# A change to a kernel

A Trainium2 kernel in raw Bass. Each change is traced through the code before it is run; then its result is given, and at the end why.

## The inputs

The reference program's inputs, by name, type and shape:

~~~text
L0_attn_query: float32 [1, 4096, 256]
L0_attn_Wq: float32 [256, 256]
L0_attn_bq: float32 [256]
L0_attn_Wk: float32 [256, 256]
L0_attn_bk: float32 [256]
L0_attn_Wv: float32 [256, 256]
L0_attn_bv: float32 [256]
L0_attn_Wo: float32 [256, 256]
L0_attn_bo: float32 [256]
L0_attn_gq: float32 [256]
L0_attn_betaq: float32 [256]
L0_attn_gk: float32 [256]
L0_attn_betak: float32 [256]
L0_attn_gv: float32 [256]
L0_attn_betav: float32 [256]
L0_attn_go: float32 [256]
L0_attn_betao: float32 [256]
L0_attn_scale: float32 []
L0_ffn_scale: float32 [256]
L0_ffn_centroids: float32 [8, 256]
L0_ffn_up_w: float32 [8, 256, 1024]
L0_ffn_down_w: float32 [8, 512, 256]
~~~

## The kernel

This version passes the check below. Parts that the changes do not touch are left out, as marked.

~~~python
from contextlib import ExitStack
import concourse.bass as bass
from concourse import mybir
ALU = mybir.AluOpType
ACT = mybir.ActivationFunctionType
AX = mybir.AxisListType
F32 = mybir.dt.float32
F32R = mybir.dt.float32r
BF16 = mybir.dt.bfloat16
I32 = mybir.dt.int32
U16 = mybir.dt.uint16
P = 128
N = 4096
D = 256
DC = D // P
NT = N // P
E = 8
HID = 512
HC = HID // P
ST = NT + E - 1
RING = 6
CH = 4
CT = CH * P
NCH = NT // CH
YW = 3 * D + E
ROWA = 2 * D + 2
RA = 12
LN_EPS = 1e-5
RMS_EPS = 1e-6
# ... lines 30 to 36 stand in the diff
    with ExitStack() as ctx:
        sem = lambda name: ctx.enter_context(nc.semaphore(name))
        block_arena = [(nc.sbuf_base + 63) // 64 * 64]
        def place(name, shape, dt, at=None):
            size = 4 if dt in (F32, F32R, I32) else 2
            for n in shape[1:]:
                size *= n
            size = (size + 31) // 32 * 32
            if at is None:
                at = block_arena[0]
                block_arena[0] += size
            return nc.alloc_sbuf_tensor_at(name, shape, dt, offset=at), at
        up_raw, at_up = place("up_raw", [P, E, DC, 2 * HID], F32)
        up_lo, _ = place("up_lo", [P, E, DC, 2 * HID], F32R, at=at_up)
        down_sb, at_down = place("down_sb", [P, E, HC, D], F32)
        v_sp, _ = place("v_sp", [P, NT, D], BF16, at=at_down)
        q_t, _ = place("q_t", [P, NCH, DC, CT], BF16, at=at_down + 2 * NT * D)
        w_raw, _ = place("w_raw", [P, 4, DC, D + 1], F32, at=at_down)
        w_ctr, _ = place("w_ctr", [P, 4, DC, D], F32, at=at_down + 8448)
        ctr, _ = place("ctr", [P, DC, D], F32, at=at_down + 16896)
        up_hi, at_hi = place("up_hi", [P, E, DC, 2 * HID], F32R)
        xs, _ = place("xs", [P, NT, D], F32, at=at_hi)
        q_sp, _ = place("q_sp", [P, RING, D], BF16, at=at_hi + 32768)
        k_sp, _ = place("k_sp", [P, RING, D], BF16, at=at_hi + 32768 + 2 * RING * D)
# ... lines 61 to 68 left out
        wo_hi, _ = place("wo_hi", [P, DC, D], F32R)
        wo_lo, _ = place("wo_lo", [P, DC, D], F32R)
        thr, at_thr = place("thr", [P, 4 * D], F32)
        b_row, at_brow = place("b_row", [P, 4 * D], BF16)
        b_pick, _ = place("b_pick", [P, P], BF16)
# ... lines 74 to 79 left out
        fs_row, _ = place("fs_row", [P, D], F32)
        cst, _ = place("cst", [P, C_END], BF16)
        ident16, _ = place("ident16", [P, P], BF16)
        ones16, _ = place("ones16", [P, P], BF16)
        at_w_end = block_arena[0]
        xn, at_xn = zip(*[place(f"xn{k}", [P, D + 2], F32) for k in range(4)])
        ident, _ = place("ident", [P, P], F32)
        mean_w, _ = place("mean_w", [P, P], F32, at=at_small + 4096)
        ones32, _ = place("ones32", [P, P], F32)
        zeros16, _ = place("zeros16", [P, CT], BF16, at=at_set)
        vec_raw, _ = place("vec_raw", [NV, P], F32, at=at_set + 1024)
        vc, _ = place("vc", [P, NV], F32)
        cen_raw, _ = place("cen_raw", [E, D], F32, at=at_set + 2048)
        cen_fs, _ = place("cen_fs", [E, D + 1], F32, at=at_set + 3072)
        fs_e, _ = place("fs_e", [E, D], F32, at=at_set + 4160)
        cen_t, _ = place("cen_t", [P, DC, E], F32, at=at_set + 5184)
        beta8, _ = place("beta8", [8, P], F32, at=at_set + 5248)
        sgn8, _ = place("sgn8", [8, P], BF16, at=at_set + 5760)
        lim8, _ = place("lim8", [8, 4, P], F32, at=at_set + 6016)
# ... lines 99 to 105 stand in the diff
        inv_var, _ = place("inv_var", [P, NT], F32)
        var_in, _ = place("var_in", [P, NT, 2], F32)
        inv_std, _ = place("inv_std", [P, NT, 2], F32)
        pv, _ = place("pv", [P, 2, 4], F32)
        nmr, _ = place("nmr", [P, NT], F32)
        ss, _ = place("ss", [P, NT, 4], F32)
        rs, _ = place("rs", [P, NT, 4], F32)
        ny, _ = place("ny", [P, E], F32)
        dots, _ = place("dots", [P, NT, E + 1], F32, at=at_small + 6912)
        ra, _ = place("ra", [P, NT, E], F32, at=at_xh[0])
        rb, _ = place("rb", [P, NT, E], F32, at=at_xh[1])
        hot, _ = place("hot", [P, NT, E], F32, at=at_xl[0])
        hot16, _ = place("hot16", [P, NT, E], BF16, at=at_small + 4608)
        eidx, _ = place("eidx", [P, E], F32)
        lev, _ = place("lev", [P, NT], F32)
        rt, _ = place("rt", [P, 4, NT], F32)
        r8, _ = place("r8", [P, 6, E], F32)
        col_no, _ = place("col_no", [P, P], F32)
        tile_base, _ = place("tile_base", [P, NT], F32)
        row_no, _ = place("row_no", [P, 1], F32)
        tile_no, _ = place("tile_no", [P, ST], F32)
        tcmp, _ = place("tcmp", [1, ST, E], F32, at=at_small + 5632)
        tex, _ = place("tex", [1, ST], F32)
        expert, _ = place("expert", [1, ST], I32)
        slot_id, _ = place("slot_id", [P, ST], I32)
        pool_passed, dve_passed = sem("pool_passed"), sem("dve_passed")
        sc16, _ = place("sc16", [P, D], BF16)
        sv_row, _ = place("sv_row", [P, D], F32, at=at_sq[0])
        m_f, _ = place("m_f", [P, D], F32, at=at_xl[1])
        m_hi, _ = place("m_hi", [P, D], BF16, at=at_sq[1])
        m_lo, _ = place("m_lo", [P, D], BF16, at=at_sq[1] + 2 * D)
        neg16, _ = place("neg16", [P, 2], BF16)
        thr2, _ = place("thr2", [P, 2], F32)
# ... lines 139 to 146 left out
        high_hot, _ = place("high_hot", [P, HT, ST], BF16, at=at_brow)
        assert 2 * HT * ST <= 6 * D and 4 * HT * ST <= 12 * D
        assert at_high[1] + 4 * HT * ST <= block_arena[0]
        slot_f, _ = place("slot_f", [P, ST], F32)
        over = [at_w]
        def over_weights(name, n, shape, dt=F32):
            made = []
# ... lines 154 to 165 left out
        bank = [ctx.enter_context(nc.psum_tensor(f"bank{k}", [P, 512], F32)) for k in range(8)]
        rows_a = nc.dram_tensor("rows_a", (N, ROWA), F32, kind="Internal").ap()
        lim_rows = nc.dram_tensor("lim_rows", (8, P), F32, kind="Internal").ap()
# ... lines 169 to 175 left out
        sum_rows = cst[:, C_SUM:C_END]
        ld_w = [sem(f"ld_w{p}") for p in range(4)]
        ld_c, ld_t, ld_b, x_loaded = sem("ld_c"), sem("ld_t"), sem("ld_b"), sem("x_loaded")
        x_copied, up_loaded, down_loaded = sem("x_copied"), sem("up_loaded"), sem("down_loaded")
        consts_set = sem("consts_set")
        vec_turned, w_turned, vec_kept, bias_mean = sem("vec_turned"), sem("w_turned"), sem("vec_kept"), sem("bias_mean")
        cols_made, sgn_rows, w_based, ctr_made, w_high = (sem("cols_made"), sem("sgn_rows"), sem("w_based"),
                                                         sem("ctr_made"), sem("w_high"))
        thr_kept, b_kept, cen_summed, w_split = sem("thr_kept"), sem("b_kept"), sem("cen_summed"), sem("w_split")
        ld_f, cen_scaled, cen_turned, cen_kept = sem("ld_f"), sem("cen_scaled"), sem("cen_turned"), sem("cen_kept")
        ld_eye, ld_vec, ld_beta, x_first = sem("ld_eye"), sem("ld_vec"), sem("ld_beta"), sem("x_first")
# ... lines 187 to 194 stand in the diff
        group_n, aggr_done, norm_n, sq_done = sem("group_n"), sem("aggr_done"), sem("norm_n"), sem("sq_done")
        out_n, neg_made, rows_clear = sem("out_n"), sem("neg_made"), sem("rows_clear")
        stats_done, rstd_done, xn_done, rms_put = sem("stats_done"), sem("rstd_done"), sem("xn_done"), sem("rms_put")
        xt_done, hi_done, lo_done = sem("xt_done"), sem("hi_done"), sem("lo_done")
        row_put = [sem(f"row_put{k}") for k in range(4)]
        qk_done, v_done, squared, rs_done = sem("qk_done"), sem("v_done"), sem("squared"), sem("rs_done")
        spiked, dots_done, var_n, st_n = sem("spiked"), sem("dots_done"), sem("var_n"), sem("st_n")
        ms_n = sem("ms_n")
        inv_n, nx_done, table_read = sem("inv_n"), sem("nx_done"), sem("table_read")
        sums_done, qt_done, qt_kept = sem("sums_done"), sem("qt_done"), sem("qt_kept")
        hot_done, ranks_done, pos_done, slot_hot, slots_summed, slots_made = (
            sem("hot_done"), sem("ranks_done"), sem("pos_done"), sem("slot_hot"), sem("slots_summed"), sem("slots_made"))
        m_done, cvec_done, sv_done = sem("m_done"), sem("cvec_done"), sem("sv_done")
        at_done, at_spiked, wo_done, wo_sq, wo_rs, s_made = (sem("at_done"), sem("at_spiked"), sem("wo_done"),
                                                            sem("wo_sq"), sem("wo_rs"), sem("s_made"))
        s_put = [sem(f"s_put{k}") for k in range(2)]
        got_a, got_s = ([sem(f"{name}{k}") for k in range(4)] for name in ("got_a", "got_s"))
        sent = [sem(f"sent{k}") for k in range(4)]
        ext_done, ext_kept, up_done, gate_done, act_done = (sem("ext_done"), sem("ext_kept"), sem("up_done"),
                                                          sem("gate_done"), sem("act_done"))
        up_high, up_ready, ext_high = sem("up_high"), sem("up_ready"), sem("ext_high")
        hid_high, d_high, d_low = sem("hid_high"), sem("d_high"), sem("d_low")
        eht_done, eht_kept, down_done, z_done, g_done, sg_done, o_done = (
            sem("eht_done"), sem("eht_kept"), sem("down_done"), sem("z_done"), sem("g_done"), sem("sg_done"), sem("o_done"))
        def after(eng, s, count):
            if not isinstance(count, int) or count > 0:
                eng.wait_ge(s, count)
        def tile_of(buffer, t):
            return buffer[:, bass.ds(t, 1), :].rearrange("p a n -> p (a n)")
        def chain(eng, s):
            count = [0]
            def step(ins):
                count[0] += 1
                ins.then_inc(s, 1)
                eng.wait_ge(s, count[0])
            return step
        block = ctx.enter_context(nc.Block())
        @block.sync
        def _(sp):
# ... lines 234 to 243 left out
            sp.dma_start(cst[:, :].bitcast(U16), consts).then_inc(ld_t, 16)
            def load_group(g):
                sp.wait_ge(x_loaded, 16 * g)
# ... lines 247 to 268 left out
                if c:
                    sp.wait_ge(s_made, CH * c)
                    sp.dma_start(rows_s[(c - 1) * CT:c * CT, :].rearrange("(t p) n -> p t n", p=P),
                                 s_out[(c - 1) % 2][:, :, :]).then_inc(s_put[(c - 1) % 2], 16)
# ... lines 273 to 280 stand in the diff
            pe.wait_ge(eye_kept, 1)
            pe.wait_ge(sgn_made, 1)
            for n in range(8):
                last = pe.matmul(bank[6 + n // 4][:, n % 4 * P:(n % 4 + 1) * P], ident16[0:8, n:n + 1].broadcast_to([8, P]),
# ... lines 285 to 307 left out
            def sums():
                pe.wait_ge(vec_kept, 1)
                pe.wait_ge(consts_set, 4)
                pe.matmul(bank[6][:, 8:16], mean_w[:, :], vc[:, B_:B_ + 8], start=True, stop=True)
                pe.wait_ge(sq_cen, 1)
                for c in range(DC):
                    last = pe.matmul(bank[6][:, 0:E], ones32[:, :], small[:, 64 + E * c:64 + E * c + E],
# ... lines 315 to 326 stand in the diff
                t, s = k + RA * i, k % 2
                pe.wait_ge(xn_done, t + 1)
                if k == 0:
                    pe.wait_ge(vec_kept, 1)
                    pe.wait_ge(cols_set, 2)
                after(pe, lo_done, t)
# ... lines 333 to 335 left out
            def project(k, i):
# ... lines 337 to 340 left out
                for to, c0, c1, done in ((qk_bank[k % 3], 0, 2 * D, qk_done), (v_bank[s], 2 * D, YW, v_done)):
                    if done is qk_done:
                        if k >= 3:
                            pe.wait_ge(spiked, 3 * (t - 2))
                    else:
                        if k == 0:
# ... lines 347 to 349 left out
                            pe.wait_ge(fs_kept, 1)
                        after(pe, dots_done, t - 1)
                    for n, (left, right) in enumerate(((x_hi, w_hi), (x_hi, w_lo), (x_lo, w_hi))):
                        for c in range(DC):
                            last = pe.matmul(to[:, 0:c1 - c0], left[s][:, c, :], right[:, c, c0:c1],
                                             start=(n == 0 and c == 0), stop=(n == 2 and c == DC - 1))
                    last.then_inc(done, 1)
# ... lines 357 to 363 stand in the diff
                pe.wait_ge(spiked, 3 * (t + 1))
                after(pe, qt_kept, t)
                for c in range(DC):
                    last = pe.transpose(qt_bank[:, 64 * c:64 * c + 64].bitcast(BF16),
# ... lines 368 to 373 left out
                pe.matmul(bank[6][:, D:2 * D], pick[:, bass.ds(4 * t, P)], tile_of(v_sp, t),
                          start=False, stop=False, skip_group_check=True).then_inc(sums_done, 1)
            def step_a(k, i):
                if k < NT:
                    transpose_x(k, i)
                if 0 <= k - 1 < NT:
# ... lines 380 to 385 stand in the diff
                                 ident[0:NV, FS_ + c:FS_ + c + 1].broadcast_to([NV, P]), vec_raw[:, :], start=True, stop=True)
            last.then_inc(fs_rows, 1)
            turn_centroids()
            centre(1, bank[2])
            step_a(0, 0)
            pe.wait_ge(cen_kept, 1)
            centre(2, bank[3])
            step_a(1, 0)
# ... lines 394 to 400 stand in the diff
                    step_a(k, i)
            def attend_near(c, h):
                ps, hs = bank[h], slice(h * P, (h + 1) * P)
                if c == 0:
                    pe.wait_ge(lo_done, NT)
                    after(pe, spiked, 3 * (NT - 1) * h)
# ... lines 407 to 416 left out
            def attend_sums(c, h):
                ps, hs = bank[h], slice(h * P, (h + 1) * P)
                pe.matmul(ps[:, :], sc16[:, hs], blk_tab[:, c * CT:(c + 1) * CT], start=False, stop=False)
                for part in (m_hi, m_lo):
                    last = pe.matmul(ps[:, :], part[:, hs], q_t[:, c, h, :], start=False,
                                     stop=(part is m_lo))
                last.then_inc(at_done, 1)
            def attend(c):
                for h in range(DC):
                    attend_near(c, h)
                    attend_sums(c, h)
# ... lines 428 to 438 stand in the diff
                    after(pe, s_made, CH * (c - 2) + 2 * pair + 2)
                    for n in range(2):
                        tl = 2 * pair + n
# ... lines 442 to 450 left out
            pe.matmul(bank[7][:, 0:D], sum_rows, sc16[:, :], start=True, stop=True).then_inc(sv_done, 1)
            pe.wait_ge(m_done, 2)
            pe.wait_ge(neg_made, 1)
# ... lines 454 to 551 left out
        def _(act):
            act.dma_start(vec_raw[:, :], vectors).then_inc(ld_vec, 16)
            act.dma_start(ident[:, :], eye).then_inc(ld_eye, 16)
            act.dma_start(beta8[:, :], vectors[BETA_:BETA_ + 8, :]).then_inc(ld_beta, 16)
            act.dma_start(cen_raw[:, :], centroids).then_inc(ld_c, 16)
            act.dma_start(fs_e[:, :], vectors[FS_:FS_ + DC, :].rearrange("a b -> (a b)").unsqueeze(0)
                          .broadcast_to([E, D])).then_inc(ld_f, 16)
            act.wait_ge(consts_set, 2)
# ... lines 560 to 566 stand in the diff
                    act.wait_ge(x_loaded, 16 * (k // 4 + RA // 4 * i + 1))
                if k >= 4:
                    act.wait_ge(xt_done, t - 3)
                    act.wait_ge(sq_done, t - 3)
                    act.wait_ge(row_put[k % 4], 16 * (k // 4 + RA // 4 * i))
                act.activation(xn[k % 4][:, 0:D], tile_of(xs, t), ACT.Identity, bias=nmr[:, bass.ds(t, 1)],
                               scale=inv_std[:, bass.ds(t, 1), 0:1].rearrange("p a b -> p (a b)")).then_inc(xn_done, 1)
            def base(p):
# ... lines 575 to 588 left out
            act.activation(fs_row[:, :], bank[5][:, 0:D], ACT.Copy).then_inc(fs_kept, 1)
            normalize(0, 0)
            act.wait_ge(cen_kept, 1)
            act.activation(w_hi[:, :, 3 * D:YW], cen_t[:, :, :], ACT.Copy).then_inc(w_high, 1)
# ... lines 593 to 599 stand in the diff
                    act.wait_ge(xt_done, t + 1)
                    act.activation(x_hi[s][:, :, :], xt_bank[:, 0:D].rearrange("p (c n) -> p c n", c=DC),
                                   ACT.Copy).then_inc(hi_done, 1)
                if k + 1 < NT:
                    normalize(k + 1, i)
                if k >= 1:
                    u, su = t - 1, (k - 1) % 2
                    act.wait_ge(qk_done, u + 1)
                    if k == 1:
                        act.wait_ge(table_read, 1)
                    for n in range(3):
                        if n == 2:
                            act.wait_ge(v_done, u + 1)
                        after(act, squared, 3 * (u - 1) + n + 1)
                        src = qk_bank[(k - 1) % 3][:, n * D:(n + 1) * D] if n < 2 else v_bank[su][:, 0:D]
                        act.activation(junk[n][:, :], src, ACT.Square,
                                       accum_out=tile_of(ss, u)[:, n:n + 1]).then_inc(squared, 1)
                    act.wait_ge(sq_done, u + 1)
                    after(act, nx_done, u)
                    act.activation(junk[3][:, :], sq[su][:, :], ACT.Square,
                                   accum_out=tile_of(dots, u)[:, E:E + 1]).then_inc(nx_done, 1)
            step_a(0, 0)
# ... lines 622 to 634 stand in the diff
                for pair in range(2):
                    act.wait_ge(wo_done, 2 * c + pair + 1)
                    for n in range(2):
                        m = 2 * pair + n
                        after(act, wo_sq, CH * (c - 1) + m + 1)
                        act.activation(junk[m][:, :], bank[2 + 2 * s + pair][:, n * D:(n + 1) * D], ACT.Square,
                                       accum_out=ss_out(c, m)).then_inc(wo_sq, 1)
            def ss_out(c, n):
                return ss[:, bass.ds(c * CH + n, 1), 3:4].rearrange("p a b -> p (a b)")
            def high_parts(e):
                for half in range(DC):
                    if e == E - 1:
# ... lines 647 to 656 stand in the diff
                if c == 3:
                    act.wait_ge(pos_done, 2)
                if c < NCH - 3:
                    high_parts(c + 2)
            def turned_high(k, i):
# ... lines 662 to 664 left out
                act.activation(e_xh[k % 2][:, :, :], bank[7][:, 0:D].rearrange("p (c n) -> p c n", c=DC),
                               ACT.Copy).then_inc(ext_high, 1)
# ... lines 667 to 669 left out
            def step_c(k, i):
# ... lines 671 to 675 left out
                if 0 <= k - 1 < ST:
# ... lines 677 to 679 left out
                    act.activation(d_hi[:, :, :], down_sb[:, bass.ds(e, 1), :, :].rearrange("p a c n -> p (a c) n"),
                                   ACT.Copy).then_inc(d_high, 1)
# ... lines 682 to 702 left out
        def _(dve):
            V = nc.vector
            step = chain(dve, dve_n)
            V.memset(zeros16[:, :], 0.0).then_inc(consts_set, 1)
            step(V.memset(ctr[:, :, :], 1.0 / D))
            for m, val in ((ones16, 1.0), (ones32, 1.0), (mean_w, 1.0 / D)):
                V.memset(m[:, :], val).then_inc(consts_set, 1)
            dve.wait_ge(ld_eye, 16)
            V.tensor_copy(ident16[:, :], ident[:, :]).then_inc(eye_kept, 1)
            dve.wait_ge(ld_vec, 16)
            gain8 = vec_raw[G_:G_ + 8, :]
            V.tensor_scalar(sgn8[:, :], gain8, 0.0, 2.0, ALU.is_ge, ALU.mult).then_inc(sgn_made, 1)
            for c in range(DC):
                last = V.tensor_tensor(ctr[:, c, c * P:(c + 1) * P], ctr[:, c, c * P:(c + 1) * P], ident[:, :], ALU.subtract)
            step(last)
            dve.wait_ge(vec_turned, 1)
            V.tensor_copy(vc[:, :], bank[4][:, 0:NV]).then_inc(vec_kept, 1)
            dve.wait_ge(vec_kept, 1)
# ... lines 721 to 754 stand in the diff
                V.tensor_tensor(x_lo[s][:, :, :], xt_bank[:, 0:D].rearrange("p (c n) -> p c n", c=DC),
                                x_hi[s][:, :, :].bitcast(F32), ALU.subtract).then_inc(lo_done, 1)
            def centred(p):
                dve.wait_ge(sgn_rows, p // 2 + 1)
                V.scalar_tensor_tensor(w_ctr[:, p, :, :],
                                       bank[6 + p // 2][:, p % 2 * D:(p % 2 + 1) * D].unsqueeze(1).broadcast_to([P, DC, D]),
                                       -1.0, ctr[:, :, :], ALU.add, ALU.mult).then_inc(ctr_made, 1)
            def weights_low(p, source):
                dve.wait_ge(w_high, p + 1 if p < 1 else p + 2)
                hi, lo = (w[:, :, p * D:(p + 1) * D] if p < 3 else o[:, :, :] for w, o in ((w_hi, wo_hi), (w_lo, wo_lo)))
                V.scalar_tensor_tensor(lo, source[:, :].rearrange("p (c n) -> p c n", c=DC), 1.0 if p < 3 else -1.0,
                                       hi.bitcast(F32), ALU.mult, ALU.subtract).then_inc(w_split, 1)
            centred(0)
# ... lines 768 to 781 stand in the diff
            V.tensor_tensor(small[:, 64:80], small[:, 48:64], small[:, 48:64], ALU.mult).then_inc(sq_cen, 1)
            weights_low(0, bank[1])
# ... lines 784 to 826 stand in the diff
                if k == 0 and n == 2:
                    dve.wait_ge(thr_kept, 16)
                r = tile_of(rs, t)
                source = qk_bank[k % 3][:, n * D:(n + 1) * D] if n < 2 else v_bank[s][:, 0:D]
                into = (q_sp[:, k % RING, :], k_sp[:, k % RING, :], tile_of(v_sp, t))[n]
                V.scalar_tensor_tensor(into, source,
                                       r[:, n:n + 1], thr[:, n * D:(n + 1) * D], ALU.mult, ALU.is_ge).then_inc(spiked, 1)
            def keep_dots(k, i):
                V.tensor_copy(tile_of(dots, k + RA * i)[:, 0:E], v_bank[k % 2][:, D:D + E]).then_inc(dots_done, 1)
            def keep_qt(k, i):
                t = k + RA * i
                dve.wait_ge(qt_done, t + 1)
# ... lines 839 to 881 stand in the diff
            dve.wait_ge(nx_done, NT)
            step(V.tensor_copy(sv_row[:, :], bank[7][:, 0:D]))
            step(V.scalar_tensor_tensor(m_f[:, :], bank[6][:, 0:D], 2.0, sv_row[:, :], ALU.mult, ALU.subtract))
            step(V.tensor_tensor(m_f[:, :].rearrange("p (c n) -> p c n", c=DC),
                                 m_f[:, :].rearrange("p (c n) -> p c n", c=DC),
                                 head.unsqueeze(1).broadcast_to([P, DC, P]), ALU.mult))
            step(V.tensor_copy(m_hi[:, :], m_f[:, :]))
            V.tensor_tensor(m_lo[:, :], m_f[:, :], m_hi[:, :], ALU.subtract).then_inc(m_done, 1)
# ... lines 890 to 895 left out
            dve.wait_ge(tables_made, 6)
# ... lines 897 to 900 left out
            def attention_spikes(k, i):
                c, s = k + 2 * i, k % 2
                after(dve, wo_done, 2 * (c - 1))
                for h in range(DC):
                    dve.wait_ge(at_done, DC * c + h + 1)
                    V.tensor_scalar(a_sp[s][:, h, :], bank[h][:, :], scale, thr2[:, h:h + 1], ALU.mult,
                                    ALU.is_ge).then_inc(at_spiked, 1)
# ... lines 908 to 1006 left out
            def step_c(k, i):
# ... lines 1008 to 1016 left out
                if 0 <= k - 1 < ST:
# ... lines 1018 to 1021 left out
                    V.tensor_tensor(e_hl[1 - b][:, :, :], bank[6][:, :].rearrange("p (c n) -> p c n", c=HC),
                                    e_hh[1 - b][:, :, :].bitcast(F32), ALU.subtract).then_inc(eht_kept, 1)
                if 0 <= k - 2 < ST:
# ... lines 1025 to 1029 left out
                    V.tensor_tensor(o[:, :], e_z[b][:, :], row_s[(k - 2) % 4][:, :], ALU.mult).then_inc(sg_done, 1)
                    dve.wait_ge(sg_done, s - 1)
                    V.tensor_tensor(o[:, :], o[:, :], row_a[(k - 2) % 4][:, D + 2:2 * D + 2], ALU.add).then_inc(o_done, 1)
                if k < ST:
                    dve.wait_ge(gate_done, s + 1)
                    dve.wait_ge(up_done, 2 * s + 2)
                    V.scalar_tensor_tensor(e_h[b][:, :], bank[0][:, :], row_a[k % 4][:, D + 1:D + 2], e_h[b][:, :],
                                           ALU.mult, ALU.mult).then_inc(act_done, 1)
# ... lines 1038 to 1045 left out
        def _(pool):
            G = nc.gpsimd
            step = chain(pool, pool_n)
            def held(s, count):
                after(pool, s, count)
                pool.sem_inc(pool_passed, 1)
            G.memset(eps3[:, :], D * LN_EPS)
            step(G.memset(half_neg[:, :, :], -0.5))
# ... lines 1054 to 1085 stand in the diff
                held(rs_done, t - 1)
                G.tensor_tensor(pv[:, s, 0:3], tile_of(ss, t)[:, 0:3], eps3[:, :], ALU.add).then_inc(norm_n, 1)
                held(norm_n, t + 1)
                halves = half_neg[:, :, :].rearrange("p a b -> p (a b)")[:, 0:3]
                G.tensor_tensor(tile_of(rs, t)[:, 0:3], pv[:, s, 0:3], halves, ALU.pow).then_inc(rs_done, 1)
            def scaled(k, i):
                t = k + 4 * i
# ... lines 1093 to 1122 stand in the diff
                    of = lambda buffer: buffer[:, bass.ds(c * CH + 2 * pair, 2), 3:4].rearrange("p a b -> p (a b)")
                    held(wo_sq, CH * c + 2 * pair + 2)
                    held(wo_rs, 2 * c + pair - 1)
                    G.tensor_tensor(pv[:, pair, 0:2], of(ss), eps3[:, 0:2], ALU.add).then_inc(out_n, 1)
                    held(out_n, 2 * c + pair + 1)
                    G.tensor_tensor(of(rs), pv[:, pair, 0:2], half_neg[:, 0, :], ALU.pow).then_inc(wo_rs, 1)
            def gather_a(s):
                after(pool, o_done, s - 3)
                G.indirect_dma_start(row_a[s % 4][:, :], None, rows_a,
                                     bass.IndirectOffsetOnAxis(ap=slot_id[:, s:s + 1], axis=0),
                                     bounds_check=N - 1, oob_is_err=False).then_inc(got_a[s % 4], 16)
            def gather_s(s):
                G.indirect_dma_start(row_s[s % 4][:, :], None, rows_s,
                                     bass.IndirectOffsetOnAxis(ap=slot_id[:, s:s + 1], axis=0),
                                     bounds_check=N - 1, oob_is_err=False).then_inc(got_s[s % 4], 16)
# ... lines 1138 to 1210 left out
    return bits(consts), bits(blocks.transpose(1, 0, 2, 3).reshape(P, N)), np.eye(P, dtype=np.float32)
# ... lines 1212 to 1230 left out
~~~

## The check

Each version is built for the chip and then run in the instruction-level simulator with its race detector on. The run must end, and the outputs must be finite and agree with the reference within bounds. A version can fail by a data race, a semaphore race, a deadlock, NaN or inf, wrong values, a read of memory that it has not written, or a refusal by the build. The simulator fills memory that was never written with NaN and refuses most reads of bytes that still belong to an earlier tile.

## Change 1, to the kernel above

~~~diff
--- before.py
+++ after.py
@@ -30,7 +30,14 @@
 G_, B_, BETA_, FS_, SCALE_ = 0, 8, 16, 24, 26
 NV = 27
 C_NEAR, C_TRI, C_PICK, C_SCAN, C_HEAD, C_SUM, C_END = 0, 384, 640, 896, 1024, 1152, 1280
-WARM = 6
+WARM = 8
+QUADS = 12
+GROUPS = QUADS // 2 + (NT - QUADS) // 4
+def group_of(t):
+    first = t // 2 * 2 if t < QUADS else t // 4 * 4
+    return (first // 2 if t < QUADS else first // 4 + 3), first, 2 if t < QUADS else 4
+STATS_AT = {0: (4,), 1: (5,), 2: (6,), 3: (7,), 4: (8,), 5: (9,), 6: (10,), 7: (11, 12), 8: (13, 14),
+            **{k: (k + 6,) for k in range(9, NT - 6)}}
 UP_AT = {7 * u // 4: u for u in range(2 * E)}
 DOWN_FREED = {1: (4,), 3: (5,), 5: (0, 6), 7: (1, 2, 3, 7)}
 def build(nc, x, wq, wk, wv, wo, vectors, centroids, up_w, down_w, consts, blocks, eye, out):
@@ -99,7 +106,7 @@
         small, _ = place("small", [P, 128], F32)
         b16, _ = place("b16", [P, 24], BF16)
         eps3, _ = place("eps3", [P, 3], F32)
-        half_neg, _ = place("half_neg", [P, 2, 2], F32)
+        half_neg, _ = place("half_neg", [P, 4, 2], F32)
         st6, _ = place("st6", [P, 4, 6], F32)
         mv2, _ = place("mv2", [P, 4, 2], F32)
         neg_mean, _ = place("neg_mean", [P, NT], F32)
@@ -187,8 +194,8 @@
         eye_kept, sgn_made, lim_made, lim_put, fs_rows, fs_kept, bo_rows, lim_n, sq_cen, cen_split = (
             sem("eye_kept"), sem("sgn_made"), sem("lim_made"), sem("lim_put"), sem("fs_rows"), sem("fs_kept"),
             sem("bo_rows"), sem("lim_n"), sem("sq_cen"), sem("cen_split"))
-        cols_set = sem("cols_set")
-        ny_kept = sem("ny_kept")
+        cols_set, gain_inv = sem("cols_set"), sem("gain_inv")
+        ny_kept, bias_n, pick_set = sem("ny_kept"), sem("bias_n"), sem("pick_set")
         sgn = small[:, 0:8]
         tables_made = sem("tables_made")
         dve_n, pool_n = sem("dve_n"), sem("pool_n")
@@ -273,8 +280,10 @@
         @block.tensor
         def _(pe):
             pe.wait_ge(consts_set, 1)
-            for n in range(WARM):
-                pe.matmul(bank[6][:, :], zeros16[:, 0:P], zeros16[:, :], start=True, stop=True)
+            def keep_warm(count):
+                for n in range(count):
+                    pe.matmul(bank[0][:, :], zeros16[:, 0:P], zeros16[:, :], start=True, stop=True)
+            keep_warm(WARM)
             pe.wait_ge(ld_vec, 16)
             pe.wait_ge(ld_eye, 16)
             pe.transpose(bank[4][0:P, 0:NV], vec_raw[:, :], ident[0:NV, 0:NV]).then_inc(vec_turned, 1)
@@ -315,12 +324,12 @@
                                      start=(c == 0), stop=(c == DC - 1))
                 last.then_inc(cen_summed, 1)
             def output_bias():
-                pe.wait_ge(cols_made, 1)
-                pe.wait_ge(ny_kept, 2)
+                pe.wait_ge(bias_n, 10)
+                pe.wait_ge(spiked, 3 * (NT - 2))
                 for n in range(DC):
                     for part in range(3):
                         at = 8 * part + 6 + n
-                        last = pe.matmul(bank[6][32 * part:32 * part + 32, n * P:(n + 1) * P],
+                        last = pe.matmul(bank[3][32 * part:32 * part + 32, n * P:(n + 1) * P],
                                          b16[:, at:at + 1].broadcast_to([P, 32]), ident16[:, :], start=True, stop=True)
                 last.then_inc(bo_rows, 1)
             def transpose_x(k, i):
@@ -357,7 +366,7 @@
             def accumulate(k, i):
                 t = k + RA * i
                 if k == 0:
-                    pe.wait_ge(b_kept, 1)
+                    pe.wait_ge(ny_kept, 2)
                     pe.matmul(bank[6][:, :], zeros16[:, 0:P], zeros16[:, :], start=True, stop=True)
                     pe.wait_ge(w_split, 4)
                     pe.wait_ge(ld_t, 16)
@@ -380,6 +389,7 @@
                     project(k - 1, i)
                 if 0 <= k - 3 < NT:
                     accumulate(k - 3, i)
+            keep_warm(2)
             centre(0, bank[1])
             for c in range(DC):
                 last = pe.matmul(bank[5][:, c * P:(c + 1) * P],
@@ -394,7 +404,6 @@
             sums()
             centre(3, bank[7])
             step_a(2, 0)
-            output_bias()
             step_a(3, 0)
             with pe.Fori(0, (NT - 8) // RA) as i:
                 for k in range(4, 4 + RA):
@@ -428,11 +437,15 @@
             for k in range(NT - 4, NT + 1):
                 step_a(k, 0)
             attend_near(0, 0)
+            output_bias()
             accumulate(NT - 2, 0)
             attend_near(0, 1)
             accumulate(NT - 1, 0)
             def project_out(c):
                 s = c % 2
+                if c == 0:
+                    pe.wait_ge(b_kept, 1)
+                    pe.wait_ge(pick_set, 1)
                 pe.wait_ge(at_spiked, DC * (c + 1))
                 for pair in range(2):
                     ps = bank[2 + 2 * s + pair]
@@ -560,7 +573,7 @@
             act.activation(junk[0][:, 0:1], ones16[:, 0:1], ACT.Silu).then_inc(table_read, 1)
             def normalize(k, i):
                 t = k + RA * i
-                act.wait_ge(rstd_done, k // 2 + RA // 2 * i + 1)
+                act.wait_ge(rstd_done, group_of(t)[0] + 1)
                 if k < 2:
                     act.wait_ge(x_first, 16)
                 else:
@@ -593,7 +606,7 @@
             weights_high(1, bank[2])
             def keep_output_bias():
                 act.wait_ge(bo_rows, 1)
-                act.activation(b_row[0:96, 3 * D:4 * D], bank[6][0:96, 0:D], ACT.Copy).then_inc(b_kept, 1)
+                act.activation(b_row[0:96, 3 * D:4 * D], bank[3][0:96, 0:D], ACT.Copy).then_inc(b_kept, 1)
             def step_a(k, i):
                 t, s = k + RA * i, k % 2
                 if k < NT:
@@ -622,13 +635,7 @@
             weights_high(2, bank[3])
             step_a(1, 0)
             weights_high(3, bank[7])
-            step_a(2, 0)
-            keep_output_bias()
-            step_a(3, 0)
-            with act.Fori(0, (NT - 8) // RA) as i:
-                for k in range(4, 4 + RA):
-                    step_a(k, i)
-            for k in range(NT - 4, NT + 1):
+            for k in range(2, NT + 1):
                 step_a(k, 0)
             def squares_out(k, i):
                 c, s = k + 2 * i, k % 2
@@ -647,10 +654,11 @@
                         act.wait_ge(at_done, DC * NCH // 2 * (half + 1))
                     act.activation(up_hi[:, e, half, :], up_raw[:, e, half, :], ACT.Copy,
                                    scale=vc[:, FS_ + half:FS_ + half + 1]).then_inc(up_high, 1)
-            act.wait_ge(stats_done, NT // 2)
+            act.wait_ge(stats_done, GROUPS)
             act.wait_ge(up_loaded, 16 * DC * E)
-            for e in range(2):
-                high_parts(e)
+            high_parts(0)
+            keep_output_bias()
+            high_parts(1)
             act.wait_ge(sums_done, NT)
             for c in range(NCH - 1):
                 squares_out(c % 2, c // 2)
@@ -721,34 +729,34 @@
             gain = vc[:, G_:G_ + 8]
             V.tensor_scalar(w_raw[:, 0:3, :, D:D + 1].rearrange("p a c n -> p (a c) n"), vc[:, B_:B_ + 6].unsqueeze(2),
                             -1.0, None, ALU.mult)
-            def stats(k, i, part):
-                t, two = k + RA * i, bass.ds(k // 2 * 2 + RA * i, 2)
-                m, v = (mv2[:, k % 4 // 2 * 2:k % 4 // 2 * 2 + 2, n] for n in range(2))
-                eps, ms = (var_in[:, two, n:n + 1].rearrange("p a b -> p (a b)") for n in range(2))
+            def stats(t, part):
+                group, first, size = group_of(t)
+                these, at = slice(first, first + size), first % 4
+                m, v = (mv2[:, at:at + size, n] for n in range(2))
+                eps, ms = (var_in[:, these, n:n + 1].rearrange("p a b -> p (a b)") for n in range(2))
+                last = t == first + size - 1
                 if part == 0:
-                    if k < 2:
+                    if t < 2:
                         dve.wait_ge(x_first, 16)
                     else:
-                        dve.wait_ge(x_loaded, 16 * (k // 4 + RA // 4 * i + 1))
-                    V.bn_stats(st6[:, k % 4, :], tile_of(xs, t)).then_inc(st_n, 1)
+                        dve.wait_ge(x_loaded, 16 * (t // 4 + 1))
+                    V.bn_stats(st6[:, t % 4, :], xs[:, t, :]).then_inc(st_n, 1)
                 if part == 1:
                     dve.wait_ge(st_n, t + 1)
                     dve.sem_inc(dve_passed, 1)
-                    V.bn_aggr(mv2[:, k % 4, :], st6[:, k % 4, :]).then_inc(aggr_done, 1)
-                if part == 2 and k % 2:
+                    V.bn_aggr(mv2[:, t % 4, :], st6[:, t % 4, :]).then_inc(aggr_done, 1)
+                if part == 2 and last:
                     dve.wait_ge(aggr_done, t + 1)
                     V.tensor_scalar(eps, v, LN_EPS, None, ALU.add).then_inc(var_n, 1)
-                    V.tensor_scalar(neg_mean[:, two], m, -1.0, None, ALU.mult)
-                if part == 3 and k % 2:
-                    dve.wait_ge(var_n, k // 2 + RA // 2 * i + 1)
-                    V.reciprocal(inv_var[:, two], eps).then_inc(inv_n, 1)
-                if part == 4 and k % 2:
-                    dve.wait_ge(inv_n, k // 2 + RA // 2 * i + 1)
-                    step_ms(V.tensor_tensor(ms, v, inv_var[:, two], ALU.mult), k, i)
+                    V.tensor_scalar(neg_mean[:, these], m, -1.0, None, ALU.mult)
+                if part == 3 and last:
+                    dve.wait_ge(var_n, group + 1)
+                    V.reciprocal(inv_var[:, these], eps).then_inc(inv_n, 1)
+                if part == 4 and last:
+                    dve.wait_ge(inv_n, group + 1)
+                    V.tensor_tensor(ms, v, inv_var[:, these], ALU.mult).then_inc(ms_n, 1)
+                    dve.wait_ge(ms_n, group + 1)
                     V.tensor_scalar(ms, ms, RMS_EPS, None, ALU.add).then_inc(stats_done, 1)
-            def step_ms(made, k, i):
-                made.then_inc(ms_n, 1)
-                dve.wait_ge(ms_n, k // 2 + RA // 2 * i + 1)
             def low_part(k, i):
                 t, s = k + RA * i, k % 2
                 dve.wait_ge(hi_done, t + 1)
@@ -768,14 +776,11 @@
             centred(1)
             for part in range(5):
                 for k in range(2):
-                    stats(k, 0, part)
+                    stats(k, part)
             centred(2)
-            dve.wait_ge(ld_beta, 16)
-            row_step = chain(dve, lim_n)
-            V.tensor_scalar(lim8[:, 1, :], beta8[:, :], -1.0 / 16, 1.0 / 16, ALU.mult, ALU.add)
-            V.tensor_scalar(lim8[:, 2, :], gain8, 0.0, 1e20 / 16, ALU.is_equal, ALU.mult)
-            row_step(V.scalar_tensor_tensor(lim8[:, 0, :], gain8, -1.0, gain8, ALU.mult, ALU.max))
-            row_step(V.tensor_scalar(lim8[:, 0, :], lim8[:, 0, :], 1e-30, None, ALU.max))
+            step(V.scalar_tensor_tensor(lim8[:, 0, :], gain8, -1.0, gain8, ALU.mult, ALU.max))
+            step(V.tensor_scalar(lim8[:, 0, :], lim8[:, 0, :], 1e-30, None, ALU.max))
+            V.reciprocal(lim8[:, 3, :], lim8[:, 0, :]).then_inc(gain_inv, 1)
             dve.wait_ge(cen_turned, 1)
             step(V.tensor_copy(small[:, 48:64], bank[3][:, 32:48]))
             V.tensor_copy(cen_t[:, :, :], bank[3][:, 0:16].rearrange("p (c n) -> p c n", c=DC)).then_inc(cen_kept, 1)
@@ -784,43 +789,53 @@
             dve.wait_ge(w_high, 2)
             V.tensor_tensor(w_lo[:, :, 3 * D:YW], cen_t[:, :, :], w_hi[:, :, 3 * D:YW].bitcast(F32),
                             ALU.subtract).then_inc(cen_split, 1)
-            row_step(V.reciprocal(lim8[:, 3, :], lim8[:, 0, :]))
-            row_step(V.tensor_tensor(lim8[:, 3, :], lim8[:, 1, :], lim8[:, 3, :], ALU.mult))
-            V.tensor_tensor(lim8[:, 3, :], lim8[:, 3, :], lim8[:, 2, :], ALU.subtract).then_inc(lim_made, 1)
-            centred(3)
-            for part in range(5):
-                for k in range(2, 4):
-                    stats(k, 0, part)
             weights_low(1, bank[2])
             low_part(0, 0)
+            for part in range(2):
+                for k in range(2, 4):
+                    stats(k, part)
             weights_low(2, bank[3])
-            def output_bias():
+            for part in range(2, 5):
+                for k in range(2, 4):
+                    stats(k, part)
+            centred(3)
+            def keep_sums():
                 dve.wait_ge(cen_summed, 1)
-                step(V.tensor_copy(small[:, 88:96], bank[6][:, 8:16]))
+                V.tensor_copy(small[:, 88:96], bank[6][:, 8:16])
                 V.tensor_copy(ny[:, :], bank[6][:, 0:E]).then_inc(ny_kept, 2)
+            def output_bias(part):
                 bm, bc = small[:, 104:108], small[:, 112:120]
-                step(V.tensor_scalar(sgn, gain, 0.0, 2.0, ALU.is_ge, ALU.mult))
-                step(V.tensor_scalar(sgn, sgn, -1.0, None, ALU.add))
-                step(V.tensor_tensor(bm, small[:, 88:96:2], small[:, 89:96:2], ALU.add))
-                step(V.tensor_tensor(bc.rearrange("p (a b) -> p a b", b=2),
-                                     vc[:, B_:B_ + 8].rearrange("p (a b) -> p a b", b=2),
-                                     bm.unsqueeze(2).broadcast_to([P, 4, 2]), ALU.subtract))
-                step(V.tensor_tensor(bc, bc, sgn, ALU.mult))
-                for part in range(3):
-                    last = V.tensor_copy(b16[:, 8 * part:8 * part + 8], bc)
-                    if part < 2:
-                        step(last)
-                        step(V.tensor_tensor(bc, bc, b16[:, 8 * part:8 * part + 8], ALU.subtract))
-                last.then_inc(cols_made, 1)
+                after(dve, bias_n, part)
+                if part == 0:
+                    made = V.tensor_scalar(sgn, gain, 0.0, 2.0, ALU.is_ge, ALU.mult)
+                elif part == 1:
+                    made = V.tensor_scalar(sgn, sgn, -1.0, None, ALU.add)
+                elif part == 2:
+                    dve.wait_ge(ny_kept, 2)
+                    made = V.tensor_tensor(bm, small[:, 88:96:2], small[:, 89:96:2], ALU.add)
+                elif part == 3:
+                    made = V.tensor_tensor(bc.rearrange("p (a b) -> p a b", b=2),
+                                           vc[:, B_:B_ + 8].rearrange("p (a b) -> p a b", b=2),
+                                           bm.unsqueeze(2).broadcast_to([P, 4, 2]), ALU.subtract)
+                elif part == 4:
+                    made = V.tensor_tensor(bc, bc, sgn, ALU.mult)
+                elif part in (5, 7, 9):
+                    at = 4 * (part - 5)
+                    made = V.tensor_copy(b16[:, at:at + 8], bc)
+                else:
+                    at = 4 * (part - 6)
+                    made = V.tensor_tensor(bc, bc, b16[:, at:at + 8], ALU.subtract)
+                made.then_inc(bias_n, 1)
             def put_rms(k, i):
                 t = k + RA * i
                 dve.wait_ge(xn_done, t + 1)
                 V.tensor_copy(xn[k % 4][:, D + 1:D + 2],
                               inv_std[:, bass.ds(t, 1), 1:2].rearrange("p a b -> p (a b)")).then_inc(rms_put, 1)
-            def shifts(k, i):
-                two = bass.ds(k + 2 + RA * i, 2)
-                dve.wait_ge(group_n, k // 2 + 2 + RA // 2 * i)
-                V.tensor_tensor(nmr[:, two], inv_std[:, two, 0:1].rearrange("p a b -> p (a b)"), neg_mean[:, two],
+            def shifts(t):
+                group, first, size = group_of(t)
+                these = slice(first, first + size)
+                dve.wait_ge(group_n, group + 1)
+                V.tensor_tensor(nmr[:, these], inv_std[:, these, 0:1].rearrange("p a b -> p (a b)"), neg_mean[:, these],
                                 ALU.mult).then_inc(rstd_done, 1)
             def spikes(k, i, n):
                 t, s = k + RA * i, k % 2
@@ -839,43 +854,35 @@
                 at = k % CH * P
                 V.tensor_copy(q_t[:, bass.ds(k // CH + RA // CH * i, 1), :, at:at + P].rearrange("p a c n -> p (a c) n"),
                               qt_bank[:, 0:P].bitcast(BF16).rearrange("p (c n) -> p c n", c=DC)).then_inc(qt_kept, 1)
-            def step_a(k, i, ahead):
+            def step_a(k):
                 if 0 < k < NT:
-                    low_part(k, i)
+                    low_part(k, 0)
                 if k < NT:
-                    put_rms(k, i)
-                if ahead:
-                    stats(k + 4, i, 0)
-                if ahead:
-                    stats(k + 4, i, 1)
+                    put_rms(k, 0)
+                for part in range(2):
+                    for t in STATS_AT.get(k, ()):
+                        stats(t, part)
+                if 0 <= k - 9 < 10:
+                    output_bias(k - 9)
                 if 0 <= k - 2 < NT:
-                    dve.wait_ge(rs_done, k - 1 + RA * i)
+                    dve.wait_ge(rs_done, k - 1)
                 for n in range(3):
                     if 0 <= k - 2 < NT:
-                        spikes(k - 2, i, (2, 0, 1)[n])
+                        spikes(k - 2, 0, (2, 0, 1)[n])
                         if n == 0:
-                            keep_dots(k - 2, i)
-                    if ahead:
-                        stats(k + 4, i, n + 2)
-                if k % 2 == 0 and 4 <= k + 2 < NT:
-                    shifts(k, i)
+                            keep_dots(k - 2, 0)
+                    for t in STATS_AT.get(k, ()):
+                        stats(t, n + 2)
+                if 4 <= k + 2 < NT and group_of(k + 2)[1] == k + 2:
+                    shifts(k + 2)
                 if 0 <= k - 3 < NT:
-                    keep_qt(k - 3, i)
-            step_a(0, 0, True)
-            step_a(1, 0, True)
-            output_bias()
+                    keep_qt(k - 3, 0)
+            for k in range(2):
+                step_a(k)
+            keep_sums()
             weights_low(3, bank[7])
-            step_a(2, 0, True)
-            step(V.memset(b_pick[:, :], 0.0))
-            for part in range(3):
-                last = V.memset(b_pick[32 * part:32 * part + 1, :], 1.0)
-            last.then_inc(consts_set, 1)
-            step_a(3, 0, True)
-            with dve.Fori(0, (NT - 8) // RA) as i:
-                for k in range(4, 4 + RA):
-                    step_a(k, i, True)
-            for k in range(NT - 4, NT + 3):
-                step_a(k, 0, False)
+            for k in range(2, NT + 3):
+                step_a(k)
             dve.wait_ge(sums_done, NT)
             V.tensor_copy(sc16[:, :], bank[6][:, D:2 * D]).then_inc(m_done, 1)
             dve.wait_ge(sv_done, 1)
@@ -1054,32 +1061,24 @@
             for k in range(4):
                 last = G.memset(xn[k][:, D:D + 1], 1.0)
             last.then_inc(cols_set, 1)
+            step(G.memset(b_pick[:, :], 0.0))
+            for part in range(3):
+                last = G.memset(b_pick[32 * part:32 * part + 1, :], 1.0)
+            last.then_inc(pick_set, 1)
             G.memset(cen_fs[:, D:D + 1], 0.0).then_inc(cols_set, 1)
             pool.wait_ge(ld_c, 16)
             pool.wait_ge(ld_f, 16)
             step(G.tensor_tensor(cen_fs[:, 0:D], cen_raw[:, :], fs_e[:, :], ALU.mult))
             G.tensor_tensor(cen_fs[:, 1:D], cen_fs[:, 1:D], cen_fs[:, 0:1].broadcast_to([E, D - 1]),
                             ALU.subtract).then_inc(cen_scaled, 1)
-            G.iota(col_no[:, :], [[1, P]], base=0, channel_multiplier=0,
-                   allow_small_or_imprecise_dtypes=True).then_inc(tables_made, 1)
-            G.iota(tile_base[:, :], [[P, NT]], base=-N, channel_multiplier=0,
-                   allow_small_or_imprecise_dtypes=True).then_inc(tables_made, 1)
-            G.iota(row_no[:, :], [[0, 1]], base=0, channel_multiplier=1,
-                   allow_small_or_imprecise_dtypes=True).then_inc(tables_made, 1)
-            G.iota(eidx[:, :], [[1, E]], base=E, channel_multiplier=0,
-                   allow_small_or_imprecise_dtypes=True).then_inc(tables_made, 1)
-            G.iota(lev[:, :], [[P, NT]], base=0, channel_multiplier=0,
-                   allow_small_or_imprecise_dtypes=True).then_inc(tables_made, 1)
-            G.iota(tile_no[:, :], [[1, ST]], base=0, channel_multiplier=0,
-                   allow_small_or_imprecise_dtypes=True).then_inc(tables_made, 1)
-            def inverse_stds(pair):
-                held(stats_done, pair + 1)
-                two = bass.ds(2 * pair, 2)
-                G.tensor_tensor(inv_std[:, two, :], var_in[:, two, :], half_neg[:, :, :], ALU.pow).then_inc(group_n, 1)
-                if isinstance(pair, int) and pair < 2:
-                    held(group_n, pair + 1)
-                    G.tensor_tensor(nmr[:, two], inv_std[:, two, 0:1].rearrange("p a b -> p (a b)"), neg_mean[:, two],
-                                    ALU.mult).then_inc(rstd_done, 1)
+            def inverse_stds(group, first, size):
+                held(stats_done, group + 1)
+                these = bass.ds(first, size)
+                G.tensor_tensor(inv_std[:, these, :], var_in[:, these, :], half_neg[:, 0:size, :], ALU.pow).then_inc(group_n, 1)
+                if isinstance(first, int) and first < 4:
+                    held(group_n, group + 1)
+                    G.tensor_tensor(nmr[:, these], inv_std[:, these, 0:1].rearrange("p a b -> p (a b)"),
+                                    neg_mean[:, these], ALU.mult).then_inc(rstd_done, 1)
             def norms(k, i):
                 t, s = k + 4 * i, k % 2
                 held(squared, 3 * (t + 1))
@@ -1093,30 +1092,53 @@
                 held(xn_done, t + 1)
                 held(nx_done, t - 1)
                 G.tensor_tensor(sq[k % 2][:, :], xn[k % 4][:, 0:D], fs_row[:, :], ALU.mult).then_inc(sq_done, 1)
-            def step_a(k, i, ahead):
+            def step_a(k, i):
                 if k >= 1:
                     norms(k - 1, i)
                 if k < NT:
                     scaled(k, i)
-                if ahead and k % 2 == 1:
-                    inverse_stds(k // 2 + 2 * i + 2)
-            inverse_stds(0)
+            pool.wait_ge(ld_beta, 16)
+            pool.wait_ge(ld_vec, 16)
+            G.tensor_scalar(lim8[:, 1, :], beta8[:, :], -1.0 / 16, 1.0 / 16, ALU.mult, ALU.add).then_inc(lim_n, 1)
+            G.tensor_scalar(lim8[:, 2, :], vec_raw[G_:G_ + 8, :], 0.0, 1e20 / 16, ALU.is_equal, ALU.mult).then_inc(lim_n, 1)
+            inverse_stds(*group_of(0))
+            pool.wait_ge(gain_inv, 1)
+            held(lim_n, 2)
+            G.tensor_tensor(lim8[:, 3, :], lim8[:, 1, :], lim8[:, 3, :], ALU.mult).then_inc(lim_n, 1)
+            held(lim_n, 3)
+            G.tensor_tensor(lim8[:, 3, :], lim8[:, 3, :], lim8[:, 2, :], ALU.subtract).then_inc(lim_made, 1)
             pool.wait_ge(lim_made, 1)
             pool.dma_start(lim_rows, lim8[:, 3, :]).then_inc(lim_put, 16)
-            inverse_stds(1)
+            G.iota(col_no[:, :], [[1, P]], base=0, channel_multiplier=0,
+                   allow_small_or_imprecise_dtypes=True).then_inc(tables_made, 1)
+            G.iota(tile_base[:, :], [[P, NT]], base=-N, channel_multiplier=0,
+                   allow_small_or_imprecise_dtypes=True).then_inc(tables_made, 1)
+            G.iota(row_no[:, :], [[0, 1]], base=0, channel_multiplier=1,
+                   allow_small_or_imprecise_dtypes=True).then_inc(tables_made, 1)
+            G.iota(eidx[:, :], [[1, E]], base=E, channel_multiplier=0,
+                   allow_small_or_imprecise_dtypes=True).then_inc(tables_made, 1)
+            G.iota(lev[:, :], [[P, NT]], base=0, channel_multiplier=0,
+                   allow_small_or_imprecise_dtypes=True).then_inc(tables_made, 1)
+            G.iota(tile_no[:, :], [[1, ST]], base=0, channel_multiplier=0,
+                   allow_small_or_imprecise_dtypes=True).then_inc(tables_made, 1)
             pool.wait_ge(lim_put, 16)
             pool.dma_start(thr[:, :], lim_rows.rearrange("a b -> (a b)").unsqueeze(0).broadcast_to([P, 4 * D])) \
                 .then_inc(thr_kept, 16)
+            inverse_stds(*group_of(2))
             pool.wait_ge(ld_t, 16)
             G.tensor_scalar(neg16[:, :], sum_rows[:, 0:2], -16.0, None, ALU.mult).then_inc(neg_made, 1)
             pool.wait_ge(fs_kept, 1)
-            for k in range(4):
-                step_a(k, 0, True)
-            with pool.Fori(0, NT // 4 - 3) as i:
-                for k in range(4, 8):
-                    step_a(k, i, True)
-            for k in range(NT - 8, NT + 1):
-                step_a(k, 0, k < NT - 4)
+            for k in range(QUADS - 4):
+                step_a(k, 0)
+                if k % 2 == 1:
+                    inverse_stds(*group_of(k + 3))
+            with pool.Fori(0, (NT - QUADS) // 4) as i:
+                for k in range(8, 12):
+                    step_a(k, i)
+                    if k == 9:
+                        inverse_stds(QUADS // 2 + i, QUADS + 4 * i, 4)
+            for k in range(NT - 4, NT + 1):
+                step_a(k, 0)
             def norms_out(k, i):
                 c = k + 2 * i
                 for pair in range(2):
~~~

### Trace

1. Hunks in order.
 - Constants: `WARM` 8, `QUADS` 12, `GROUPS` = 6+5 = 11, `group_of`, `STATS_AT`.
 - `half_neg` becomes [P,4,2], 32 bytes, the same rounded size.
 - New semaphores `gain_inv`, `bias_n`, `pick_set`.
 - PE: warm matmuls go to bank 0 and two more are added. `output_bias` moves to bank 3 after `attend_near(0, 0)`. `accumulate` waits `ny_kept` in place of `b_kept`. `project_out(0)` waits `b_kept` and `pick_set`.
 - ACT: `normalize` waits by group, the loop is unrolled, `keep_output_bias` reads bank 3 between `high_parts(0)` and `high_parts(1)`, and `stats_done` is awaited at 11.
 - DVE: stats by group, limits partly moved away, `centred(3)` later, bias in ten parts, loop unrolled.
 - Pool: `b_pick`, limits, later iotas, grouped `inverse_stds`, loop of 5 trips.

2. Groups. t=0..11 give groups 0..5 of two tiles. t=12 gives 12//4+3=6 and t=28 gives 10. `STATS_AT` lists 4..10 at k=0..6, (11,12) at 7, (13,14) at 8, and k+6 for 9..25, so 15..31. Every tile appears once and in rising order, so `st_n`, `aggr_done` and `stats_done` keep their meaning, and `stats_done` ends at 11 as ACT awaits.

3. Are `st6` and `mv2`, four slots each, overwritten too early? At k=7 `bn_stats` of 12 writes st6[0], last read by aggr(8), and `aggr_done` >= 10 was awaited at k=5. Aggr(12) writes mv2[0], last read by group 4, whose `ms_n` was awaited at k=5, while group 5 reads mv2[2:4]. Tile 14 takes slot 2 at k=8, after group 5 ended at k=7. The quad 12..15 is reduced at k=9 from mv2[0:4]; aggr(16) comes at k=10. No slot is lost.

4. Does every group get its powers? Pool calls `group_of(k + 3)` at k=1,3,5,7: first tiles 4,6,8,10. The loop runs (32-12)/4=5 trips, at k=9 giving groups 6..10 with first 12,16,20,24,28. Its `step_a` covers 8..27, and the tail 28..32. `shifts` fires at k=2,4,6,8 and then 10,14,...,26, for first tiles 4,6,8,10,12,...,28, each waiting `group_n` group+1. Pool makes `rstd_done` 1 and 2, and DVE makes 3..11. DVE's third follows `group_n` 3, issued on Pool after the second `nmr` operation. Pool's queue is FIFO on each core and an instruction's semaphore fires only when all cores are done, so the two earlier counts come first.

5. Can the later quad close a cycle? First trip, first=12: ACT step 11 needs `rstd_done` 7 from DVE step 10, which needs `group_n` 7 from Pool k=9, which needs `stats_done` 7 from DVE step 9. DVE step 9 needs `rs_done` 8 from Pool norms(7), with squares from ACT step 8. Pool k=9 needs `squared` 27 from ACT step 9, whose normalize(10) needs group 5, shifted at DVE step 8. Each arrow points to an earlier step. The last quad, 28, repeats this 16 steps later.

6. Start-up order. DVE `weights_low(2)` needs `w_high` 4, issued by ACT before its `step_a(1)`; that step's normalize(2) is the first to need `rstd_done` 2. DVE then finishes stats 2 and 3, and Pool reaches `inverse_stds(*group_of(2))` after `gain_inv`, which DVE issued earlier. `centred(3)` follows without a wait on ACT step 1, so PE `centre(3)` can go. Pool reaches `scaled(0)` after `fs_kept`, which ACT posts before `normalize(0)`. No cycle appears in the printed waits.

7. Limits. Pool waits `ld_beta` and `ld_vec`, writes lim8 rows 1 and 2 (`lim_n` 2), waits `gain_inv` for DVE's reciprocal, then uses `lim_n` 3 before `lim_made`. The formula is unchanged. lim8 row 0 is produced by stepped DVE operations. All operands are in SBUF, so Pool may touch them. What later overlays `at_set` is left out. However, `thr_kept` precedes the first spikes, hence also the last printed read of `zeros16` there.

8. Bank 6: with `b_kept` gone, does `accumulate(0)` clear a bank still being read? Its readers are DVE's two copies in `keep_sums`. `ny_kept` is on the second, and VectorE is strict FIFO; the ACT read moved to bank 3. The bias part 2 awaits `ny_kept` before reading small[88:96]. VectorE's drain does not protect a same-engine read, as the Trainium skill's vector page says, but this semaphore does.

9. Bias parts run at k=9..18, ten increments. Parts 5, 7, 9 write b16 at 0, 8, 16; parts 6 and 8 subtract at 0 and 8. Each waits for the former count. PE awaits `bias_n` 10.

10. Bank 3: who else holds it? The bank lists are left out, yet `attend_near` guards bank 1 with `3 * (NT - 1)`, meaning tile 30 (30%3=0), which fits qk banks 1,2,3. Tile 29 then owns bank 3 and tile 31 bank 2. `spiked` >= 90 means tiles 0..29 are consumed, and their spikes follow `rs_done`, which follows ACT's squares. The ACT read of bank 3 ends before `b_kept`, and `project_out(0)`, the next writer of banks 2 and 3, waits for it. This respects the PSUM page's rule to guard by bank and quadrant.

11. ACT reaches `keep_output_bias` after `up_loaded` 256; `UP_AT` ends at step 26, before projection. PE output bias waits directly only for DVE's counts. `high_parts(0)` writes 8192 bytes over `xs`, whose DVE readers ended with `stats_done` 11. `high_hot` takes at most 6*D = 1536 bytes of `b_row`, and the bias starts at byte 1536.

12. `b_pick`: the zero fill is awaited by `step`, three row writes follow, and `pick_set` is on the last. Formerly `consts_set` reached 5; no printed line awaits 5, and hidden lines are not guessed at. Bank 0 warm matmuls have no reader, and transposes there follow on PE.

13. Stats now run up to six tiles ahead of k, needing `x_loaded` earlier. The SP order is left out; `xs` holds all 32 tiles, and the printed `load_group` waits only on earlier loads.

14. Weighing: no fault is found. The riskiest access is PE's bias write into bank 3 late in the projection phase, closed by `pe.wait_ge(spiked, 3 * (NT - 2))` and then `pe.wait_ge(b_kept, 1)`. Remaining risk lies in unprinted waits, mainly a hang. The forecast is a pass.

Verdict before the run: it passes the check (chance of passing: 80 in 100).

### Result

The version passed the check. It also gave the right result on a Trainium2 chip.

## Why change 1 passed

A near version deadlocked:

~~~text
DeadlockException: Deadlock detected!
simulate(): machine quiescent with 10 timeline(s) still parked — deadlock:
  Core 0: ACT waits for DVE, DVE waits for ACT.
  The program has branches, so an instruction said to be still to come may never run.
  Core 0: ACT is stuck at I-3017 (EventSemaphore, just before kernel.py:585): rstd_done (Sem161) is 0 and must be >= 1. DVE I-4197 (TensorTensor, kernel.py:838) would add 1, but comes 43 instructions after I-4123, where DVE is stuck; 8 more instructions would add to it.
[cut]
~~~

From that version to this one:

~~~diff
--- before.py
+++ after.py
@@ -1098,4 +1098,35 @@
                 if k < NT:
                     scaled(k, i)
+            pool.wait_ge(ld_beta, 16)
+            pool.wait_ge(ld_vec, 16)
+            G.tensor_scalar(lim8[:, 1, :], beta8[:, :], -1.0 / 16, 1.0 / 16, ALU.mult, ALU.add).then_inc(lim_n, 1)
+            G.tensor_scalar(lim8[:, 2, :], vec_raw[G_:G_ + 8, :], 0.0, 1e20 / 16, ALU.is_equal, ALU.mult).then_inc(lim_n, 1)
+            inverse_stds(*group_of(0))
+            pool.wait_ge(gain_inv, 1)
+            held(lim_n, 2)
+            G.tensor_tensor(lim8[:, 3, :], lim8[:, 1, :], lim8[:, 3, :], ALU.mult).then_inc(lim_n, 1)
+            held(lim_n, 3)
+            G.tensor_tensor(lim8[:, 3, :], lim8[:, 3, :], lim8[:, 2, :], ALU.subtract).then_inc(lim_made, 1)
+            pool.wait_ge(lim_made, 1)
+            pool.dma_start(lim_rows, lim8[:, 3, :]).then_inc(lim_put, 16)
+            G.iota(col_no[:, :], [[1, P]], base=0, channel_multiplier=0,
+                   allow_small_or_imprecise_dtypes=True).then_inc(tables_made, 1)
+            G.iota(tile_base[:, :], [[P, NT]], base=-N, channel_multiplier=0,
+                   allow_small_or_imprecise_dtypes=True).then_inc(tables_made, 1)
+            G.iota(row_no[:, :], [[0, 1]], base=0, channel_multiplier=1,
+                   allow_small_or_imprecise_dtypes=True).then_inc(tables_made, 1)
+            G.iota(eidx[:, :], [[1, E]], base=E, channel_multiplier=0,
+                   allow_small_or_imprecise_dtypes=True).then_inc(tables_made, 1)
+            G.iota(lev[:, :], [[P, NT]], base=0, channel_multiplier=0,
+                   allow_small_or_imprecise_dtypes=True).then_inc(tables_made, 1)
+            G.iota(tile_no[:, :], [[1, ST]], base=0, channel_multiplier=0,
+                   allow_small_or_imprecise_dtypes=True).then_inc(tables_made, 1)
+            pool.wait_ge(lim_put, 16)
+            pool.dma_start(thr[:, :], lim_rows.rearrange("a b -> (a b)").unsqueeze(0).broadcast_to([P, 4 * D])) \
+                .then_inc(thr_kept, 16)
+            inverse_stds(*group_of(2))
+            pool.wait_ge(ld_t, 16)
+            G.tensor_scalar(neg16[:, :], sum_rows[:, 0:2], -16.0, None, ALU.mult).then_inc(neg_made, 1)
+            pool.wait_ge(fs_kept, 1)
             for k in range(QUADS - 4):
                 step_a(k, 0)
~~~

The change breaks most easily at start-up. ACT runs `normalize(0, 0)` behind `act.wait_ge(rstd_done, group_of(t)[0] + 1)`, which is 1. DVE's `shifts` serves only first tiles 4, 6, 8, 10, 12, 16, 20, 24 and 28: nine increments. Counts 1 and 2 must come from Pool, through `inverse_stds(*group_of(0))` and `inverse_stds(*group_of(2))`.

The near version lacks exactly that Pool block. Its message fits: ACT is stuck with `rstd_done (Sem161) is 0 and must be >= 1`, and the sources still to come are one DVE TensorTensor plus `8 more instructions`, the nine shifts. ACT posts `w_high` for the centroid columns only after `normalize(0, 0)`. DVE is therefore likely held at `dve.wait_ge(w_high, 2)`; the printed message does not name its wait.

In the passing version Pool waits for `stats_done` 1, which DVE gives before that wait, then makes `group_n` 1 and `rstd_done` 1. The wait `pool.wait_ge(gain_inv, 1)` in the block adds no cycle, since before its `gain_inv` DVE needs from ACT only the loads `ld_eye` and `ld_vec`, which ACT issues before any wait. The order of the two groups does matter: `inverse_stds(*group_of(2))` needs `stats_done` 2, which DVE gives only after its wait for `w_high` 2, so it could not stand before `inverse_stds(*group_of(0))`. The deciding rule comes from the code and the message: a wait needs an increment that can be issued without passing that wait.

The trace in hindsight. The forecast was right. Step 4 decided it: "Pool makes `rstd_done` 1 and 2, and DVE makes 3..11", which is 2 + 9 = 11 = `GROUPS`. Step 6 supplied the start-up order. Step 14 ranked bank 3 as riskiest, whereas the near run shows what the first Pool powers prevent.

No step's conclusion is false here, but two sentences are inexact. Step 5 says "Each arrow points to an earlier step", yet Pool k=9 needs DVE step 9 and ACT step 9, which carry the same number; there is still no cycle, because neither of them needs Pool k=9. Step 8 names only the two copies in `keep_sums` as readers of bank 6; `centred(0)` and `centred(1)` read it too, but earlier in the same DVE queue, so `ny_kept` covers them.

Step 10's bank ownership was inferred from the guard 3 * 31 = 93, since the bank lists are left out. Steps 7, 11, 12 and 13 also touched left-out overlays, load order, waits or bank names. The pass settles these doubts for the simulator; on the chip, the right result is one observation and does not by itself prove every ordering.

To carry over. When the production of a semaphore is split between engines by group, list which engine makes each count. Check that the first count can be issued without passing any wait that its consumer satisfies only after its own wait for that count.
